# Four cross-attention and feed-forward layer pairs over sixteen blocks of tokens

A Trainium2 kernel in Tile, and a series of changes to it. Each change is traced through the code, then its result is given.

The kernel keeps sixteen 128-token blocks in SBUF as `k.x` and runs the entries of `LAYERS` over them, whose gated results are added to `k.x`. TensorE does the projections and transposes into PSUM. ScalarE and VectorE evacuate and normalize, GpSimd does masks, powers and indirect DMAs, and the SP queue loads weights. `l0_xattn` routes rows to experts and writes their outputs to DRAM, and `l0_returned` gathers two rows per token back; meanwhile `k.gather` fills `k.pe` column by column and `turn_positions` transposes and scales it four columns at a time. Most layers are software pipelines unrolled in Python, with tiles that share a tag taking turns in a fixed number of slots. The framework derives the waits from recorded reads and writes of tiles and from the dependencies that `behind` adds, and a tile's slot passes on only after the tile's last access.

## The inputs

The reference program's inputs, by name, type and shape:

~~~text
x: float32 [16, 128, 128]
ctx_1024: float32 [16, 128, 128]
itok_SxS2_0_2016: int32 [128, 128]
g_xattn: float32 [4]
g_ffn: float32 [4]
L0_xattn_Wg: float32 [128, 8]
L0_xattn_bg: float32 [8]
L0_xattn_W1: float32 [8, 128, 512]
L0_xattn_b1: float32 [8, 512]
L0_xattn_W2: float32 [8, 512, 128]
L0_xattn_b2: float32 [8, 128]
L0_ffn_w1: float32 [512, 128]
L0_ffn_b1: float32 [512]
L0_ffn_w2: float32 [128, 512]
L0_ffn_b2: float32 [128]
L1_xattn_Wq: float32 [128, 128]
L1_xattn_Wk: float32 [128, 128]
L1_xattn_Wv: float32 [128, 128]
L1_xattn_Wo: float32 [128, 128]
L1_ffn_sel_w: float32 [1024, 128]
L1_ffn_sel_b: float32 [1024]
L1_ffn_comp_w: float32 [8, 128, 128]
L1_ffn_comp_b: float32 [8, 128]
L2_xattn_igate_w: float32 [8, 384]
L2_xattn_igate_b: float32 [8]
L2_xattn_fgate_w: float32 [8, 384]
L2_xattn_fgate_b: float32 [8]
L2_xattn_rpe: float32 [2017, 128]
L2_xattn_ln_w: float32 [128]
L2_xattn_ln_b: float32 [128]
L2_ffn_router_w: float32 [8, 128]
L2_ffn_w1: float32 [8, 128, 512]
L2_ffn_b1: float32 [8, 512]
L2_ffn_w2: float32 [8, 512, 128]
L2_ffn_b2: float32 [8, 128]
L3_xattn_Wq: float32 [128, 128]
L3_xattn_Wk: float32 [128, 128]
L3_xattn_Wv: float32 [128, 128]
L3_xattn_gru_wi: float32 [384, 128]
L3_xattn_gru_wh: float32 [384, 128]
L3_xattn_gru_bi: float32 [384]
L3_xattn_gru_bh: float32 [384]
L3_xattn_slot_norm_w: float32 [128]
L3_xattn_input_norm_w: float32 [128]
L3_ffn_W1: float32 [512, 128]
L3_ffn_b1: float32 [512]
L3_ffn_W2: float32 [128, 512]
L3_ffn_b2: float32 [128]
~~~

## The kernel

This version passes the check below. Parts that the changes do not touch are left out, as marked.

~~~python
from contextlib import ExitStack
import concourse.bass as bass
import concourse.tile as tile
from concourse import mybir
from concourse.masks import make_identity
from concourse._compat import with_exitstack
F32 = mybir.dt.float32
BF16 = mybir.dt.bfloat16
F16 = mybir.dt.float16
FP8 = mybir.dt.float8e4
I32 = mybir.dt.int32
U32 = mybir.dt.uint32
AF = mybir.ActivationFunctionType
ALU = mybir.AluOpType
AX = mybir.AxisListType
P = 128
NB = 16
NJ = 4
BJ = NB // NJ
N = BJ * P
NE = 8
NF = 4
class Kernel:
    def __init__(self, ctx, tc, a):
        self.tc, self.nc, self.a = tc, tc.nc, a
        pool = lambda name, bufs, **kw: ctx.enter_context(tc.tile_pool(name=name, bufs=bufs, **kw))
        self.const = pool("const", 1)
        self.wts = pool("weights", 1)
        self.work = pool("work", 2)
        self.small = pool("small", 3)
        self.psum_stack = ctx.enter_context(ExitStack())
        self.banks(mm=4, tr=2, acc=2)
        self.dram = pool("dram", 1, space=bass.MemoryType.DRAM)
        self.turn = 0
        self.positions_stack = ctx.enter_context(ExitStack())
        self.positions = self.positions_stack.enter_context(tc.tile_pool(name="positions", bufs=1, side="right"))
    def banks(self, **bufs):
        self.bufs = bufs
        self.psum_stack.close()
        self.psum = self.psum_stack.enter_context(self.tc.tile_pool(name="psum", bufs=1, space=bass.MemoryType.PSUM))
    def ps(self, tag):
        tag = tag if tag in self.bufs else "bank"
        return self.psum.tile([P, 512], F32, tag=tag, name=f"ps_{tag}", bufs=self.bufs[tag])
    def w2k(self, name):
        return self.work.tile([P, 512], F32, tag="w2k", name=name, bufs=13)
    def sq(self, name, dtype=F32):
        return self.small.tile([P, P], dtype, tag="sq", name=name, bufs=14)
    def sm(self, shape, name, dtype=F32, bufs=None):
        return self.small.tile(list(shape), dtype, tag=name, name=name, bufs=bufs)
    def copy(self, out, in_):
        self.turn ^= 1
        if self.turn:
            self.nc.scalar.copy(out, in_)
        else:
            self.nc.vector.tensor_copy(out, in_)
    def mm(self, out, lhsT, rhs, start=True, stop=True):
        self.nc.tensor.matmul(out, lhsT, rhs, start=start, stop=stop)
    def transpose(self, out, in_):
        n = in_.shape[0]
        self.nc.tensor.transpose(out, in_, self.ident[:n, :n])
    def load(self, name, shape, pattern=None, tag=None, **kw):
        t = self.wts.tile(list(shape), F32, tag=tag or name, name=f"sb_{name}")
        src = self.a[name]
        if pattern:
            src = src.rearrange(pattern, **kw)
        self.nc.sync.dma_start(out=t, in_=src)
        return t
    def load_rows(self, name, n, tag=None):
        t = self.wts.tile([P, n], F32, tag=tag or name, name=f"sb_{name}")
        self.nc.sync.dma_start(out=t, in_=self.a[name].partition_broadcast(P))
        return t
    def constants(self):
        nc, const = self.nc, self.const
        self.ident = const.tile([P, P], F32, name="ident")
        make_identity(nc, self.ident)
        self.ones = const.tile([P, P], F32, name="ones")
        nc.vector.memset(self.ones, 1.0)
        self.tri = const.tile([P, P], F32, name="tri")
# ... lines 79 to 84 left out
        self.half = const.tile([P, 2], F32, name="half")
        nc.gpsimd.affine_select(
            out=self.half[:, 0:1], in_=self.ones[:, 0:1], pattern=[[0, 1]], compare_op=ALU.is_ge, fill=0.0,
            base=63, channel_multiplier=-1,
        )
        nc.gpsimd.affine_select(
            out=self.half[:, 1:2], in_=self.ones[:, 0:1], pattern=[[0, 1]], compare_op=ALU.is_ge, fill=0.0,
            base=-64, channel_multiplier=1,
        )
        self.iota = const.tile([P, P], F32, name="iota")
        nc.gpsimd.iota(self.iota, pattern=[[1, P]], base=0, channel_multiplier=0, allow_small_or_imprecise_dtypes=True)
        self.desc8 = const.tile([P, 8], F32, name="desc8")
        nc.gpsimd.iota(
            self.desc8, pattern=[[-1, 8]], base=8, channel_multiplier=0, allow_small_or_imprecise_dtypes=True
        )
    def head_mask(self, width, n):
        nc = self.nc
        every = self.const.tile([P, P // width], F32, name=f"every{width}x{n}")
# ... lines 103 to 110 left out
        mask = self.const.tile([P, n], F32, name=f"mask{width}x{n}")
        nc.vector.tensor_reduce(mask, every.rearrange("p (g h) -> p h g", h=n), AX.X, ALU.add)
        return mask
    def neg_half(self, pool, n):
        t = pool.tile([P, n], F32, name="neg_half")
        self.nc.gpsimd.memset(t, -0.5)
        return t
    def layernorm(self, j, keep=None, twice=False, pow=None):
        nc = self.nc
        st = self.sm([P, BJ, 6], "ln_st")
        mv = self.sm([P, BJ, 2], "ln_mv")
        for i in range(BJ):
            nc.vector.bn_stats(st[:, i, :], self.x[:, BJ * j + i, :])
            nc.vector.bn_aggr(mv[:, i, :], st[:, i, :])
        rs = self.sm([P, BJ], "ln_rs")
        if pow is None:
            self.rsqrt(rs, mv[:, :, 1], 1e-5)
        else:
            nc.vector.tensor_scalar(rs, mv[:, :, 1], 1e-5, None, ALU.add)
            nc.gpsimd.tensor_tensor(rs, rs, pow, ALU.pow)
        xn = keep if keep is not None else self.w2k("xn").rearrange("p (b d) -> p b d", b=BJ)
        for i in range(BJ):
            nc.vector.tensor_scalar(
                xn[:, i, :], self.x[:, BJ * j + i, :], mv[:, i, 0:1], rs[:, i : i + 1], ALU.subtract, ALU.mult
            )
        pt = self.ps("tr")
        for i in range(BJ):
            self.transpose(pt[:, i * P : (i + 1) * P], xn[:, i, :])
        if twice:
            nc.scalar.activation(self.chunk(self.xnT, j), pt, AF.Copy, scale=2.0)
        else:
            self.copy(self.chunk(self.xnT, j), pt)
        return xn
    def normed_rows(self, j, half):
        nc = self.nc
        st = self.sm([P, BJ, 6], "ln_st")
# ... lines 147 to 151 left out
        nc.vector.tensor_scalar(rs, mv[:, :, 1], 1e-5, None, ALU.add)
        nc.gpsimd.tensor_tensor(rs, rs, half, ALU.pow)
        xn = self.w2k("xn").rearrange("p (b d) -> p b d", b=BJ)
        done = [
            nc.vector.tensor_scalar(
                xn[:, i, :], self.x[:, BJ * j + i, :], mv[:, i, 0:1], rs[:, i : i + 1], ALU.subtract, ALU.mult
            )
            for i in range(BJ)
        ]
        return xn, done[1::2]
    def behind(self, dma, after):
        self.tc.add_manual_dep(
            dma.ins, after.ins.name,
            mybir.DependencyInfo(mybir.DependencyClass.Sync, mybir.DependencyReason.SCHED_ONLY),
            reason="gathers are spread",
        )
    def rsqrt(self, out, in_, eps):
        nc = self.nc
        nc.vector.tensor_scalar(out, in_, eps, None, ALU.add)
        nc.scalar.activation(out, out, AF.Sqrt)
        nc.vector.reciprocal(out, out)
    def chunk(self, t, j):
        return t[:, BJ * j : BJ * (j + 1), :].rearrange("p b t -> p (b t)")
    def add(self, b, out, gate):
        self.nc.vector.scalar_tensor_tensor(
            self.x[:, b, :], out, self.gate[:, gate : gate + 1], self.x[:, b, :], ALU.mult, ALU.add
        )
    def add_chunk(self, j, out, gate):
        x = self.chunk(self.x, j)
        self.nc.vector.scalar_tensor_tensor(x, out, self.gate[:, gate : gate + 1], x, ALU.mult, ALU.add)
def bc(ap, shape):
    return ap.to_broadcast(list(shape))
def pipeline(n, *stages):
    kept = {}
    for t in range(n + max(lag for _, lag in stages)):
        for s, (fn, lag) in enumerate(stages):
            u = t - lag
            if 0 <= u < n:
                kept[u, s] = fn(u, kept.pop((u, s - 1))) if s else fn(u)
def l0_xattn(k):
    nc = k.nc
    NBLK = 2 * NB + NE - 1
    M = 1.5 * 2.0**23
    wg = k.load("L0_xattn_Wg", [P, NE])
    bg = k.load_rows("L0_xattn_bg", NE)
    b2 = k.wts.tile([P, NE, P], F32, name="l0_b2")
    nc.sync.dma_start(out=b2.rearrange("p e d -> p (e d)"), in_=k.a["L0_xattn_b2"].rearrange("e d -> (e d)").partition_broadcast(P))
    w2 = k.load("L0_xattn_W2", [P, NE, NF * P], "e p f -> p e f", tag="w16b")
    half = k.neg_half(k.const, BJ)
    along = k.const.tile([P, P], BF16, name="l0_along")
    nc.vector.tensor_copy(along, k.iota)
    down = k.const.tile([P, 1], F32, name="l0_down")
    nc.gpsimd.iota(down, pattern=[[0, 1]], base=0, channel_multiplier=1, allow_small_or_imprecise_dtypes=True)
    on = k.const.tile([P, NE, NB], F32, name="l0_on")
    nc.vector.memset(on, 1.0)
    nc.vector.memset(on[:, :, 0:1], 0.0)
    rows_d = k.dram.tile([NB * P, P], F32, name="l0_rows_d")
    for j in range(NJ):
        xn, done = k.normed_rows(j, half)
        for d in done:
            k.gather(d)
        nc.sync.dma_start(out=rows_d[N * j : N * (j + 1)].rearrange("(b t) d -> t b d", b=BJ), in_=xn)
    lg = k.ps("mm")[:, : NB * NE].rearrange("p (b e) -> p b e", b=NB)
# ... lines 215 to 255 left out
    nc.vector.tensor_tensor(
        picked, hot, bc(place.rearrange("p (b e) -> p b e", b=NB).unsqueeze(2), [P, NB, 2, NE]), ALU.mult
    )
    row = k.sm([P, 2 * NB], "l0_row", bufs=1)
    nc.vector.tensor_reduce(row, picked.rearrange("p b i e -> p (b i) e"), AX.X, ALU.add)
    block, off = k.sm([P, 2 * NB], "l0_block", bufs=1), k.sm([P, 2 * NB], "l0_off", bufs=1)
    nc.vector.tensor_scalar(block, row, 1.0 / P, -63.5 / P, ALU.mult, ALU.add)
    nc.vector.tensor_scalar(block, block, M, None, ALU.add)
    nc.vector.tensor_scalar(block, block, -M, None, ALU.add)
    nc.vector.scalar_tensor_tensor(off, block, -float(P), row, ALU.mult, ALU.add)
    blockb = k.sm([P, 2 * NB], "l0_blockb", BF16, bufs=1)
    nc.vector.tensor_copy(blockb, block)
    of = k.work.tile([P, 2 * NB, 2, NBLK], BF16, tag="l0_of", name="l0_of", bufs=1)
    nc.vector.tensor_tensor(
        of[:, :, 1], bc(along[:, 0:NBLK].unsqueeze(1), [P, 2 * NB, NBLK]), bc(blockb.unsqueeze(2), [P, 2 * NB, NBLK]),
        ALU.is_equal,
    )
    for i in range(2):
        nc.vector.tensor_tensor(
            of[:, i::2, 0], of[:, i::2, 1], bc(along[:, 0:NB].unsqueeze(2), [P, NB, NBLK]), ALU.mult
        )
    nc.vector.tensor_scalar(of[:, :, 1], of[:, :, 1], down, None, ALU.mult)
    pn = k.ps("mm")[: 2 * NBLK, :P]
    for n in range(2 * NB):
        if n % NB == 0:
            os = k.work.tile([P, NB, P], BF16, tag="w4k", name="l0_o", bufs=3)
        done = nc.vector.tensor_scalar(os[:, n % NB, :], along, off[:, n : n + 1], None, ALU.is_equal)
        k.mm(pn, of[:, n].rearrange("p c n -> p (c n)"), os[:, n % NB, :], start=n == 0, stop=n == 2 * NB - 1)
        if n % 4 == 3:
            k.gather(done)
    tokT = k.sq("l0_tokT")[: 2 * NBLK, :]
    nc.vector.tensor_copy(tokT, pn)
    pt = k.ps("tr")[:, : 2 * NBLK]
    k.transpose(pt, tokT)
    tok2 = k.sm([P, NBLK], "l0_tok2", bufs=1)
    nc.vector.tensor_scalar(tok2, pt[:, 0:NBLK], float(P), None, ALU.mult)
    tok = k.sm([P, NBLK], "l0_tok", I32, bufs=1)
    nc.vector.tensor_tensor(tok, tok2, pt[:, NBLK:], ALU.add)
    ended = k.w2k("l0_ended")[:, : NBLK * NE].rearrange("p (n e) -> p n e", e=NE)
    nc.vector.tensor_tensor(
        ended, bc(k.iota[:, 0:NBLK].unsqueeze(2), [P, NBLK, NE]), bc(ends.unsqueeze(1), [P, NBLK, NE]), ALU.is_ge
    )
    whose = k.sm([P, NBLK], "l0_whose", bufs=1)
    nc.vector.tensor_reduce(whose, ended, AX.X, ALU.add)
    expert = k.sm([P, NBLK], "l0_expert", I32, bufs=1)
    nc.vector.tensor_scalar(expert, whose, float(NE - 1), None, ALU.min)
    k.l0_rows = rows = k.sm([P, 2 * NB], "l0_rows", I32, bufs=1)
# ... lines 303 to 312 left out
    DEPTH = 7
    w1 = k.wts.tile([P, DEPTH, 512 + NF], F32, tag="w16a", name="l0_w1")
    known = "clamped to the number of experts on the chip"
    numbers = []
    STEP = 13
    for n in range(0, NBLK, STEP):
        _, v = nc.values_load_multi_w_load_instructions(
            expert[0:1, n : n + STEP], [mybir.EngineType.SP, mybir.EngineType.Activation, mybir.EngineType.DVE],
# ... lines 321 to 324 left out
    out_d = k.dram.tile([NBLK * P, P], F32, name="l0_out_d")
    k.l0_out_d = out_d
    def fetched(n):
        xs = k.small.tile([P, P], F32, tag="l0_xs", name="l0_xs", bufs=4)
# ... lines 329 to 337 left out
    def turned(n, args):
        xs, first = args
        pt = k.ps("tr")[:, :P]
        k.transpose(pt, xs)
        xT = k.sq("l0_xT")
        nc.scalar.copy(xT, pt)
        second = k.w2k("l0_w2")
        nc.scalar.copy(second, w2[:, bass.ds(numbers[n], 1), :].rearrange("p e f -> p (e f)"))
        return xT, first, second
    def hidden(n, args):
        xT, first, second = args
        ph, h = k.ps("mm"), k.w2k("l0_h")
        for f in range(NF):
            cols = slice(f * P, (f + 1) * P)
            k.mm(ph[:, cols], first[:, cols], xT)
        for f in range(NF):
            cols = slice(f * P, (f + 1) * P)
            bias = first[:, 512 + f : 513 + f]
            if f:
                nc.vector.tensor_scalar(h[:, cols], ph[:, cols], bias, 0.0, ALU.add, ALU.max)
            else:
                nc.scalar.activation(h[:, cols], ph[:, cols], AF.Relu, bias=bias)
        return h, second
    def output(n, args):
        h, second = args
        py = k.ps("acc")[:, :P]
        for f in range(NF):
            cols = slice(f * P, (f + 1) * P)
            k.mm(py, h[:, cols], second[:, cols], start=f == 0, stop=f == NF - 1)
        y = k.sq("l0_y")
        done = nc.vector.tensor_tensor(
            y, py, b2[:, bass.ds(numbers[n], 1), :].rearrange("p e d -> p (e d)"), ALU.add
        )
        nc.sync.dma_start(out=out_d[n * P : (n + 1) * P], in_=y)
        if n % 3 == 2:
            k.gather(done)
    pipeline(NBLK, (fetched, 0), (turned, 4), (hidden, 5), (output, 6))
def l0_returned(k, b):
    nc = k.nc
    for i in range(2):
        y = k.small.tile([P, P], F32, tag="l0_xs", name="l0_back", bufs=4)
        dma = nc.gpsimd.indirect_dma_start(
            out=y, out_offset=None, in_=k.l0_out_d,
            in_offset=bass.IndirectOffsetOnAxis(ap=k.l0_rows[:, 2 * b + i : 2 * b + i + 1].bitcast(U32), axis=0),
        )
        if len(k.l0_added) > 1:
            k.behind(dma, k.l0_added[-2])
        k.l0_added.append(
            nc.vector.scalar_tensor_tensor(
                k.x[:, b, :], y, k.l0_w[:, b, i : i + 1], k.x[:, b, :], ALU.mult, ALU.add
            )
        )
def l0_ffn(k):
    nc = k.nc
    w1 = k.load("L0_ffn_w1T", [P, 512], tag="ffn_w1")
    b1 = k.load("L0_ffn_b1T", [P, NF])
    w2 = k.load("L0_ffn_w2T", [P, NF, P], "(c p) d -> p c d", tag="ffn_w2", p=P)
    b2 = k.load_rows("L0_ffn_b2", P, tag="ffn_b2")
    wq, bq = k.wts.tile([P, NF, P], FP8, name="l0_wq"), k.wts.tile([P, P], F16, name="l0_bq")
    nc.vector.tensor_copy(wq, w2, saturate=False)
    nc.vector.tensor_copy(bq, b2)
    k.l0_added = []
    for b in range(BJ):
        l0_returned(k, b)
    def hidden(j):
        k.layernorm(j)
        hq = k.work.tile([P, NF, N], FP8, tag="w4k", name="l0f_q", bufs=3)
        for f in range(NF):
            ph = k.ps("mm")
            k.mm(ph, w1[:, f * P : (f + 1) * P], k.chunk(k.xnT, j))
            nc.scalar.activation(hq[:, f, :], ph, AF.Relu, bias=b1[:, f : f + 1], saturate=False)
            if j + 1 < NJ:
                l0_returned(k, BJ * (j + 1) + f)
            if j and f % 2:
                turn_positions(k, 2 * (j - 1) + f // 2)
        return hq
    def output(j, hq):
        py = k.ps("acc")
        for i in range(BJ):
            for f in range(NF):
                k.mm(
                    py[:, i * P : (i + 1) * P], hq[:, f, i * P : (i + 1) * P], wq[:, f, :],
                    start=f == 0, stop=f == NF - 1,
                )
        y = k.work.tile([P, N], F16, tag="w2k", name="l0f_y", bufs=13)
        nc.vector.tensor_tensor(
            y.rearrange("p (b d) -> p b d", b=BJ), py.rearrange("p (b d) -> p b d", b=BJ),
            bc(bq.unsqueeze(1), [P, BJ, P]), ALU.add,
        )
        k.add_chunk(j, y, 4)
    pipeline(NJ, (hidden, 0), (output, 1))
def l1_xattn(k):
    nc = k.nc
    k.banks(bank=8)
    H, DH, G = 16, 8, 4
    scale = DH**-0.5
    wq, wk, wv, wo = (k.load(f"L1_xattn_W{n}T", [P, P], tag=f"W{n}") for n in "qkvo")
    by_h = lambda t: t.rearrange("p (h s) -> p h s", h=4)
    neg = k.const.tile([P, 4], F32, name="l1_neg")
    nc.gpsimd.memset(neg, -1.0)
    for g in range(G):
        rows = neg[32 * g : 32 * g + 32, :]
        nc.gpsimd.affine_select(
            out=rows, in_=rows, pattern=[[-2, 4]], compare_op=ALU.is_ge, fill=0.0, base=0, channel_multiplier=1
        )
        nc.gpsimd.affine_select(
            out=rows, in_=rows, pattern=[[2, 4]], compare_op=ALU.is_ge, fill=0.0, base=1, channel_multiplier=-1
        )
    odd = k.const.tile([P, P], F32, name="l1_odd")
# ... lines 447 to 449 left out
    sel = k.const.tile([P, P], F32, name="l1_sel")
    nc.vector.tensor_copy(sel[:, 0:64], bc(odd[:, 0:1], [P, 64]))
    nc.vector.tensor_scalar(sel[:, 64:P], sel[:, 0:64], -1.0, 1.0, ALU.mult, ALU.add)
    tops = [k.const.tile([P, P], F32, name=f"l1_top{n}") for n in range(3)]
    for t in tops:
        nc.vector.memset(t, 0.0)
    two = k.wts.tile([P, 2, BJ, H, 32], F32, tag="w16b", name="l1_v")
    vs = [two[:, n] for n in range(2)]
    for v in vs:
        nc.gpsimd.memset(v, 0.0)
        nc.gpsimd.memset(v[0:64, :, :, DH : DH + 1], 1.0)
        nc.gpsimd.memset(v[64:P, :, :, 2 * DH + 1 : 2 * DH + 2], 1.0)
    qkT = {}
    def project(j):
        k.layernorm(j)
        qkT[j] = (k.w2k("l1_qT"), k.w2k("l1_kT"))
        for out, w, src in zip(qkT[j], (wq, wk), (k.xnT, k.ctxT)):
            pq = k.ps("mm")
            k.mm(pq, w, k.chunk(src, j))
            nc.scalar.copy(out, pq)
    def project_values(j):
        pv = k.ps("mm")
        for i in range(BJ):
            k.mm(pv[:, i * P : (i + 1) * P], k.ctxT[:, BJ * j + i, :], wv)
        pv4 = pv.rearrange("p (b h d) -> p b h d", b=BJ, h=H)
        nc.scalar.copy(vs[j % 2][0:64, :, :, 0:DH], pv4[0:64])
        nc.scalar.activation(vs[j % 2][64:P, :, :, DH + 1 : 2 * DH + 1], pv4[64:P], AF.Copy, scale=2.0)
    def masked(b):
        j, i = divmod(b, BJ)
        out = []
        for name, src in zip(("l1_qz", "l1_kz"), qkT[j]):
            z = k.w2k(name)
            nc.gpsimd.tensor_tensor(
                by_h(z), bc(src[:, i * P : (i + 1) * P].unsqueeze(1), [P, 4, P]), bc(k.hm8x4.unsqueeze(2), [P, 4, P]),
                ALU.mult,
            )
            out.append(z)
        return out
    def queries(b):
        if b == 0:
            project(0)
            project_values(0)
        if b % BJ == 2 and b // BJ + 1 < NJ:
            project(b // BJ + 1)
        if b % BJ == 3 and b // BJ + 1 < NJ:
            project_values(b // BJ + 1)
        return masked(b)
    def maxima(b, qk):
        qz, kz = qk
        j, i = divmod(b, BJ)
        top = tops[b % 3]
        ss = [k.ps("mm") for _ in range(G)]
        for g in range(G):
            rows = slice(32 * g, 32 * g + 32)
            k.mm(ss[g], qkT[j][0][rows, i * P : (i + 1) * P], kz[rows, :])
        for g in range(G):
            done = nc.vector.tensor_reduce(
                top[:, 32 * g : 32 * g + 8], ss[g].rearrange("p (n s) -> p n s", n=8), AX.X, ALU.max
            )
        k.gather(done)
        return qz, top
    def turned(b, qt):
        qz, top = qt
        pt = k.ps("tr")[:, :P]
        k.transpose(pt, top)
        t = k.sq("l1_topT")
        nc.scalar.copy(t, pt)
        mz = k.w2k("l1_mz")
        nc.gpsimd.tensor_tensor(
            by_h(mz), bc(t.unsqueeze(1), [P, 4, P]), bc(neg.unsqueeze(2), [P, 4, P]), ALU.mult
        )
        return qz, mz
    def weights(b, qm):
        qz, mz = qm
        j, i = divmod(b, BJ)
        ss = [k.ps("mm") for _ in range(G)]
        for n in range(2):
            for g in range(G):
                rows = slice(32 * g, 32 * g + 32)
                if n == 0:
                    k.mm(ss[g], qkT[j][1][rows, i * P : (i + 1) * P], qz[rows, :], stop=False)
                else:
                    k.mm(ss[g], sel[rows, :], mz[rows, :], start=False)
        out = []
# ... lines 534 to 538 left out
    def values(b, ws):
        j, i = divmod(b, BJ)
        po = k.ps("acc")
        for g in range(G):
# ... lines 543 to 550 left out
    def normed(b, oT):
# ... lines 552 to 558 left out
        for c in range(2):
            done = nc.vector.tensor_tensor(
                y[:, c * P : (c + 1) * P].rearrange("p (h d) -> p h d", h=H), o[:, c, :, 0:DH],
                bc(r[:, c].unsqueeze(2), [P, H, DH]), ALU.mult,
            )
        k.gather(done)
        return y
    def output(b, y):
        pt = k.ps("tr")[:, :P]
        for c in range(2):
            k.mm(pt, y[:, c * P : (c + 1) * P], k.ident, start=c == 0, stop=c == 1)
        yT = k.sq("l1_yT")
        nc.scalar.copy(yT, pt)
        return yT
    def projected(b, yT):
        pz = k.ps("acc")[:, :P]
        k.mm(pz, yT, wo)
        k.add(b, pz, 1)
# ... lines 577 to 584 left out
    for t in range(NB + 6):
        for fn, lag in stages:
            b = t - lag
            if 0 <= b < NB:
                args = (state.pop((after[fn], b)),) if fn in after else ()
                state[fn, b] = fn(b, *args)
def l1_ffn(k):
    nc = k.nc
    C = 8
    w = k.wts.tile([P, 2, C, P], F32, tag="w16a", name="l1f_w")
# ... lines 595 to 598 left out
    places = [
        k.wts.tile([P, C, N], F32, tag="w16b", name="l1f_odd"),
# ... lines 601 to 603 left out
    def logits(j, c):
        if c == 0:
            tops[j] = k.w2k("l1f_top")
        l, top = places[j % 2][:, c, :], tops[j]
        pl = k.ps("mm")
        k.mm(pl, sw[:, c, :], k.chunk(k.xnT, j))
        nc.scalar.activation(l, pl, AF.Identity, bias=sb[:, c : c + 1])
        if c == 0:
            done = nc.vector.tensor_scalar(top, pl, sb[:, c : c + 1], None, ALU.add)
        else:
            done = nc.vector.scalar_tensor_tensor(top, pl, sb[:, c : c + 1], top, ALU.add, ALU.max)
        k.gather(done)
    def chosen(j, c):
        d = places[j % 2][:, c, :]
        nc.gpsimd.tensor_tensor(d, d, tops[j], ALU.subtract)
        es[c] = e = k.w2k("l1f_e")
        nc.scalar.activation(e, d, AF.Exp)
        pc = k.ps("mm")
        k.mm(pc, cw[:, c, :], k.chunk(k.xnT, j))
        nc.scalar.activation(pc, pc, AF.Identity, bias=cb[:, c : c + 1])
        if c < C - 1:
            nc.vector.copy_predicated(pc, d.bitcast(U32), bests[j])
        bests[j] = pc
        if c % 2 == 0:
            nc.gpsimd.tensor_tensor(e, e, es[c + 1], ALU.add)
            if c == C - 2:
                tots[j] = k.ps("acc")
            k.mm(tots[j], k.ident, e, start=c == C - 2, stop=c == 0)
    def finished(j):
        r, f = k.w2k("l1f_r"), k.w2k("l1f_f")
        nc.vector.reciprocal(r, tots[j])
        nc.vector.tensor_scalar(f, r, -1.0, 1.0, ALU.mult, ALU.add)
        nc.gpsimd.tensor_tensor(f, f, r, ALU.add)
        y = k.w2k("l1f_y")
        nc.vector.tensor_tensor(y, bests[j], f, ALU.mult)
        return y
    def output(j, y):
        pt = k.ps("tr")
        for i in range(BJ):
            k.transpose(pt[:, i * P : (i + 1) * P], y[:, i * P : (i + 1) * P])
        k.add_chunk(j, pt, 5)
    k.layernorm(0)
    ys = {}
    for j in range(NJ + 1):
        for c in range(C):
            if j < NJ:
                logits(j, c)
            if j:
                chosen(j - 1, C - 1 - c)
            n, now = divmod(C * j + c - 3, 3)
            if 0 <= n <= P // 8 - 6 and not now:
                turn_positions(k, n + 6)
            if c == 3 and j + 1 < NJ:
                k.layernorm(j + 1)
            if c == 3 and j > 1:
                output(j - 2, ys.pop(j - 2))
        if j:
            ys[j - 1] = finished(j - 1)
    output(NJ - 1, ys.pop(NJ - 1))
    k.banks(mm=4, tr=2, acc=2)
def gather_positions(k):
    nc = k.nc
    G = P // 2 + 1
    at = k.const.tile([P, G], I32, name="itokT")
    nc.gpsimd.dma_start(out=at, in_=k.a["itokT"])
    k.pe = k.positions.tile([P, P, P], F32, name="pe")
    k.gathers = list(range(G))
    def gather(after):
        if k.gathers:
            g = k.gathers.pop(0)
            dma = nc.gpsimd.indirect_dma_start(
                out=k.pe[:, g if g < G - 1 else P - 1, :], out_offset=None, in_=k.a["L2_xattn_rpe"],
                in_offset=bass.IndirectOffsetOnAxis(ap=at[:, g : g + 1].bitcast(U32), axis=0),
            )
            k.behind(dma, after)
    k.gather = gather
def turn_positions(k, n):
    at = k.pe[:, 4 * n : 4 * n + 4, :] if n < P // 8 else k.pe[:, P - 1 : P, :]
    pt = k.ps("tr")
    width = at.shape[1] * P
    for i in range(at.shape[1]):
        k.transpose(pt[:, i * P : (i + 1) * P], at[:, i, :])
    k.nc.scalar.activation(at.rearrange("p v d -> p (v d)"), pt[:, :width], AF.Copy, scale=4.0)
def l2_xattn(k):
    nc = k.nc
    H, DH, G = 8, 16, 4
    gw = k.wts.tile([P, 3, 2 * H], F32, tag="l2_gw", name="l2_gw")
    gb = k.wts.tile([P, 2 * H], F32, tag="l2_gb", name="l2_gb")
# ... lines 692 to 698 left out
    nc.gpsimd.tensor_scalar(lnb, lnb, k.gate[:, 2:3], None, ALU.mult)
    half = k.neg_half(k.positions, 2 * H)
    own = k.positions.tile([P, 2], F32, name="l2_own")
    nc.vector.tensor_reduce(own, k.hm16x8.rearrange("p (g h) -> p h g", h=2), AX.X, ALU.add)
# ... lines 703 to 707 left out
    nc.vector.tensor_add(centre, centre, k.ident)
    for j in range(NJ):
        k.layernorm(j, pow=half[:, :BJ])
    vx = k.wts.tile([P, NB, H, 32], F32, tag="w16b", name="l2_vx")
    nc.gpsimd.memset(vx[:, :, :, DH:], 0.0)
    nc.gpsimd.memset(vx[:, :, :, DH : DH + 1], 1.0)
    def centred(j):
        pv = k.ps("acc")
        for i in range(BJ):
            k.mm(pv[:, i * P : (i + 1) * P], k.ctxT[:, BJ * j + i, :], centre)
        nc.scalar.copy(
            vx[:, BJ * j : BJ * (j + 1), :, 0:DH].rearrange("p b h d -> p (b h) d"),
            pv.rearrange("p (n d) -> p n d", d=DH),
        )
    sq = k.sq
    g, low = sq("l2_g"), sq("l2_low")
    gm_d = k.dram.tile([P, P], F32, name="l2_gm_d")
# ... lines 725 to 769 left out
    quarter = k.positions.tile([P, H], F32, name="l2_quarter")
    nc.vector.tensor_scalar(quarter, k.hm16x8, 0.25, None, ALU.mult)
    def queries(n):
        q = k.work.tile([P, 2, 4, H, NB], F32, tag="w4k", name="l2_qz", bufs=3)
        for c, v in enumerate((4 * n, 123 - 4 * n)):
            (nc.gpsimd if c else nc.vector).tensor_tensor(
                q[:, c], bc(by_v[:, v : v + 4, :].unsqueeze(2), [P, 4, H, NB]),
                bc(quarter.unsqueeze(1).unsqueeze(3), [P, 4, H, NB]), ALU.mult,
            )
        return q
# ... lines 780 to 798 left out
    def biased(j):
        x = k.x[:, BJ * j : BJ * (j + 1), :]
        nc.gpsimd.tensor_tensor(x, x, bc(lnb.unsqueeze(1), [P, BJ, P]), ALU.add)
# ... lines 802 to 836 left out
    def scores(u, cms):
        q = k.positions.tile([P, 2, 2, P], F32, tag="l2_q2", name="l2_q2", bufs=2)
# ... lines 839 to 857 left out
    def values(u, cs):
# ... lines 859 to 865 left out
        oT = k.positions.tile([P, 512], F32, tag="l2_oT", name="l2_oT", bufs=1)
# ... lines 867 to 871 left out
    def normed(u, pt):
# ... lines 873 to 877 left out
        t = k.positions.tile([P, n, DH], F32, tag="l2_t", name="l2_t", bufs=2)
# ... lines 879 to 888 left out
    def added(u, args):
        t, y, ss, over_d = args
        nc.vector.tensor_tensor(t, y, over_d(ss), ALU.mult)
        tb = t.rearrange("p (b h) d -> p b (h d)", b=2)
        x = k.x[:, 2 * u : 2 * u + 2, :]
        nc.vector.tensor_tensor(tb, tb, bc(lnw.unsqueeze(1), [P, 2, P]), ALU.mult)
        nc.vector.tensor_tensor(x, x, tb, ALU.add)
    pipeline(NB // 2, (decays, 0), (scores, 1), (values, 2), (normed, 2), (added, 3))
    k.positions_stack.close()
def l2_ffn(k):
    nc = k.nc
    CAP = max(1, int(P * 2.0 / NE) + 1)
    W = NE * CAP
    HB = NB // 2
    NK, WK = 3, W // 3
    k.l3_stack = ExitStack()
    k.l3_pool = k.l3_stack.enter_context(k.tc.tile_pool(name="l3_in", bufs=1, side="right"))
    stack = ExitStack()
    big = stack.enter_context(k.tc.tile_pool(name="l2f", bufs=1, side="right"))
# ... lines 908 to 912 left out
    xn = big.tile([P, NB, P], F32, name="l2f_xn")
# ... lines 914 to 958 left out
    def one_hot(b):
        o = k.w2k("l2f_o")[:, :W]
        nc.vector.tensor_tensor(o.rearrange("p (e c) -> p e c", e=NE), of_b(slot, b), slots, ALU.is_equal)
        return o
    tok = big.tile([P, NE, NB, CAP], F32, name="l2f_tok")
    def gather(b, o):
        pg = k.ps("mm")[:, :W]
        k.mm(pg, xn[:, b, :], o)
        k.copy(tok[:, :, b, :], pg.rearrange("p (e c) -> p e c", e=NE))
    pipeline(NB, (one_hot, 0), (gather, 1))
    y = big.tile([P, NB, NE, CAP], F32, name="l2f_y")
    n = HB * CAP
    def hidden(u):
        e, half = divmod(u, 2)
        src = tok[:, e, HB * half : HB * (half + 1), :].rearrange("p b c -> p (b c)")
        hs = []
        for f in range(NF):
            ph, h = k.ps("mm")[:, :n], k.w2k("l2f_h")[:, :n]
            k.mm(ph, w1[:, e, f * P : (f + 1) * P], src)
            nc.scalar.activation(h, ph, AF.Gelu, bias=b1[:, e * NF + f : e * NF + f + 1])
            hs.append(h)
        return hs
    def output(u, hs):
        e, half = divmod(u, 2)
        py = k.ps("acc")[:, :n]
        for f in range(NF):
            k.mm(py, w2[:, e * NF + f, :], hs[f], start=f == 0, stop=f == NF - 1)
        nc.vector.tensor_scalar(
            y[:, HB * half : HB * (half + 1), e, :], py.rearrange("p (b c) -> p b c", b=HB), b2[:, e : e + 1],
            None, ALU.add,
        )
    pipeline(2 * NE, (hidden, 0), (output, 1))
    def gated(b):
        o = one_hot(b)
        o3 = o.rearrange("p (e c) -> p e c", e=NE)
        nc.gpsimd.tensor_tensor(o3, o3, of_b(scf, b), ALU.mult)
        return o
    def turned(b, o):
        out = []
        for src in (o, y[:, b].rearrange("p e c -> p (e c)")):
            pt = k.ps("tr")
            for n in range(NK):
                k.transpose(pt[:WK, n * P : (n + 1) * P], src[:, n * WK : (n + 1) * WK])
            t = k.w2k("l2f_t")
            k.copy(t[:WK, : NK * P], pt[:WK, : NK * P])
            out.append(t)
        return out
    def scatter(b, ts):
        po = k.ps("acc")[:, :P]
        for n in range(NK):
            cols = slice(n * P, (n + 1) * P)
            k.mm(po, ts[0][:WK, cols], ts[1][:WK, cols], start=n == 0, stop=n == NK - 1)
        k.add(b, po, 6)
    pipeline(NB, (gated, 0), (turned, 1), (scatter, 2))
    stack.close()
def l3_inputs(k):
# ... lines 1015 to 1025 left out
    k.l3_rs = rs = pool.tile([P, NB], F32, name="l3_rs")
    k.l3_k = pool.tile([P, NJ, N], F32, name="l3_k")
    k.l3_v = pool.tile([P, NB, P + 1], F32, name="l3_v")
# ... lines 1029 to 1045 left out
def l3_xattn(k):
# ... lines 1047 to 1049 left out
    pool = stack.enter_context(k.tc.tile_pool(name="l3", bufs=2, side="right"))
    once = stack.enter_context(k.tc.tile_pool(name="l3_once", bufs=1, side="right"))
    w2k = lambda name: pool.tile([P, N], F32, tag=name, name=name)
# ... lines 1053 to 1055 left out
    bg = once.tile([P, 3], F32, name="l3_bg")
# ... lines 1057 to 1062 left out
    gate = once.tile([P, 1], F32, name="l3_gate")
# ... lines 1064 to 1068 left out
    def turn(out, src):
        for i in range(BJ):
            k.transpose(out[:, cols(i)], src[:, cols(i)])
# ... lines 1072 to 1080 left out
    def first(j):
        xn = k.layernorm(j, twice=True, pow=half).rearrange("p b d -> p (b d)")
        return scaled(xn, 1e-6)
    def normed(u):
        pt = k.ps("tr")
        turn(pt, state(u))
        return scaled(pt, 4e-6)
    def turned(sn):
        pt, snT = k.ps("tr"), w2k("l3_snT")
        turn(pt, sn)
        nc.vector.tensor_copy(snT, pt)
        return snT
    def attend(u, snT):
# ... lines 1094 to 1109 left out
        v = pool.tile([P, BJ, P + 1], F32, tag="l3_vs", name="l3_vs")
# ... lines 1111 to 1114 left out
    def updates(u, sev):
# ... lines 1116 to 1129 left out
        return up
    def hidden(u):
        pg = [k.ps(n) for n in "rzn"]
        for n, p in enumerate(pg):
            k.mm(p, wh[:, cols(n)], state(u), stop=n == 2)
        nc.scalar.activation(pg[2], pg[2], AF.Identity, bias=bg[:, 2:3])
        return pg
    def turned_up(up):
        pt, upT = k.ps("tr"), w2k("l3_upT")
        turn(pt, up)
        nc.scalar.copy(upT, pt)
        return upT
# ... lines 1142 to 1156 left out
    def next_state(u, znk):
        z, n, keep = znk
        nc.vector.scalar_tensor_tensor(n, z, 1.0, n, ALU.add, ALU.mult)
        nc.vector.scalar_tensor_tensor(state(u), keep, -0.5, n, ALU.mult, ALU.add)
    def last(j):
        pt = k.ps("tr")
        turn(pt, state(j))
        x = k.chunk(k.x, j)
        nc.vector.scalar_tensor_tensor(x, pt, gate, x, ALU.mult, ALU.add)
    U = 3 * NJ
    sn, at, ups, hid = {}, {}, {}, {}
    for t in range(-1, U + 3):
        a, b, c, d = t + 1, t - 1, t - 2, t - 3
        late = None
        if 0 <= d < U:
            late = gates(d, ups.pop(d), hid.pop(d))
        if 0 <= b < U:
            snT = turned(sn.pop(b))
        if 0 <= c < U:
            up = updates(c, at.pop(c))
        if late:
            next_state(d, late)
        if 0 <= c < U:
            hid[c] = hidden(c)
        if 0 <= b < U:
            at[b] = attend(b, snT)
        if 0 <= c < U:
            ups[c] = turned_up(up)
        if a < NJ:
            sn[a] = first(a)
        elif a < U:
            sn[a] = normed(a)
        elif a - U < NJ:
            last(a - U)
    stack.close()
    k.l3_stack.close()
    k.banks(mm=4, tr=2, acc=2)
def l3_ffn(k):
    nc = k.nc
    b1 = k.load("L3_ffn_b1T", [P, NF])
    b2 = k.load_rows("L3_ffn_b2", P, tag="ffn_b2")
    def ternary(w):
        tot = k.sm([P, 1], "l3f_tot")
        nc.vector.tensor_reduce(tot, w, AX.X, ALU.add, apply_absolute_value=True)
        pm = k.ps("mm")[:, 0:1]
        k.mm(pm, k.ones, tot)
# ... lines 1203 to 1212 left out
    ternary(w2.rearrange("p c d -> p (c d)"))
    def hidden(j):
        k.layernorm(j)
        hs = []
        for f in range(NF):
            ph, h = k.ps("mm"), k.w2k("l3f_h")
            k.mm(ph, w1[:, f * P : (f + 1) * P], k.chunk(k.xnT, j))
            nc.scalar.activation(h, ph, AF.Gelu, bias=b1[:, f : f + 1])
            hs.append(h)
        return hs
    def output(j, hs):
        py = k.ps("acc")
        for i in range(BJ):
            for f in range(NF):
                k.mm(
                    py[:, i * P : (i + 1) * P], hs[f][:, i * P : (i + 1) * P], w2[:, f, :],
                    start=f == 0, stop=f == NF - 1,
                )
        y = k.w2k("l3f_y")
        nc.vector.tensor_tensor(
            y.rearrange("p (b d) -> p b d", b=BJ), py.rearrange("p (b d) -> p b d", b=BJ),
            bc(b2.unsqueeze(1), [P, BJ, P]), ALU.add,
        )
        k.add_chunk(j, y, 7)
    pipeline(NJ, (hidden, 0), (output, 1))
LAYERS = [l0_xattn, l0_ffn, l1_xattn, l1_ffn, l2_xattn, l2_ffn, l3_xattn, l3_ffn]
@with_exitstack
def kernel_body(ctx: ExitStack, tc: tile.TileContext, a: dict, out: bass.AP):
    nc = tc.nc
    k = Kernel(ctx, tc, a)
    k.constants()
    k.x = k.const.tile([P, NB, P], F32, name="x")
    k.xnT = k.const.tile([P, NB, P], F32, name="xnT")
    k.ctxT = k.const.tile([P, NB, P], F32, name="ctxT")
    nc.sync.dma_start(out=k.ctxT, in_=a["ctxT"])
    for j in range(NJ):
        nc.scalar.dma_start(
            out=k.x[:, BJ * j : BJ * (j + 1), :], in_=a["x"][BJ * j : BJ * (j + 1)].rearrange("b t d -> t b d")
        )
    k.gate = k.const.tile([P, 8], F32, name="gate")
    nc.sync.dma_start(out=k.gate[:, 0:4], in_=a["g_xattn"].partition_broadcast(P))
    nc.sync.dma_start(out=k.gate[:, 4:8], in_=a["g_ffn"].partition_broadcast(P))
    nc.scalar.activation(k.gate, k.gate, AF.Tanh)
    gather_positions(k)
    for layer in LAYERS:
        layer(k)
    for j in range(NJ):
        nc.sync.dma_start(
            out=out[BJ * j : BJ * (j + 1)].rearrange("b t d -> t b d"), in_=k.x[:, BJ * j : BJ * (j + 1), :]
        )
def laid_out(inputs):
    import numpy as np
    a = {n: np.asarray(v) for n, v in inputs.items()}
    cols = lambda v: v.reshape(-1, P).T
    ctx = a.pop("ctx_1024")
    a["ctx"] = ctx
    a["ctxT"] = ctx.transpose(2, 0, 1)
    w1, b1 = a.pop("L0_xattn_W1"), a.pop("L0_xattn_b1")
    a["L0_xattn_w1b"] = np.concatenate([w1, b1.reshape(NE, NF, P).transpose(0, 2, 1)], axis=2)
    a["L0_xattn_W2"] = a["L0_xattn_W2"].reshape(NE, NF, P, P).transpose(0, 2, 1, 3).reshape(NE, P, NF * P)
    for n in ("L0_ffn_w1", "L0_ffn_w2"):
        a[n + "T"] = a.pop(n).T
    a["L0_ffn_b1T"] = cols(a.pop("L0_ffn_b1"))
    for n in "qkvo":
        a[f"L1_xattn_W{n}T"] = a.pop(f"L1_xattn_W{n}").T
    a["L1_ffn_sel_wT"] = a.pop("L1_ffn_sel_w").reshape(P, -1, P).transpose(2, 1, 0)
    a["L1_ffn_comp_wT"] = a.pop("L1_ffn_comp_w").transpose(2, 0, 1)
    a["L1_ffn_sel_bT"] = a.pop("L1_ffn_sel_b").reshape(P, -1)
    a["L1_ffn_comp_bT"] = a.pop("L1_ffn_comp_b").T
    itok = a.pop("itok_SxS2_0_2016")
    rows = [np.concatenate([itok[g, : g + 1], itok[P - 2 - g, : P - 1 - g]]) for g in range(P // 2)]
    a["itokT"] = np.stack(rows + [itok[P - 1]], axis=1)
    for n in "if":
        a[f"L2_xattn_{n}gate_wT"] = a.pop(f"L2_xattn_{n}gate_w").T
    a["L2_ffn_router_wT"] = a.pop("L2_ffn_router_w").T
    for n in (
        "L2_ffn_b1", "L3_xattn_gru_bi", "L3_xattn_gru_bh", "L3_xattn_slot_norm_w", "L3_xattn_input_norm_w",
        "L3_ffn_b1",
    ):
        a[n + "T"] = cols(a.pop(n))
    for n in (
        "L2_ffn_b2", "L3_xattn_Wv", "L3_xattn_gru_wi", "L3_xattn_gru_wh", "L3_ffn_W1",
        "L3_ffn_W2",
    ):
        a[n + "T"] = a.pop(n).T
    return {n: np.ascontiguousarray(v) for n, v in a.items()}
def kernel(**inputs):
    import numpy as np
    import concourse.bacc as bacc
    from concourse.bass_utils import run_bass_kernel_spmd
    nc = bacc.Bacc("TRN2", target_bir_lowering=False, num_devices=1)
    arrays, aps = {}, {}
    for name, v in laid_out(inputs).items():
        arrays[f"in_{name}"] = v
        aps[name] = nc.dram_tensor(f"in_{name}", v.shape, mybir.dt.from_np(v.dtype), kind="ExternalInput").ap()
    out = nc.dram_tensor("out_0", (NB, P, P), F32, kind="ExternalOutput").ap()
    with tile.TileContext(nc, schedule_with_timeline_sim=True) as tc:
        kernel_body(tc, aps, out)
    r = run_bass_kernel_spmd(nc, [arrays], core_ids=[0])
    return r.results[0]["out_0"]
~~~

## The check

Each version is built for the chip and then run in the instruction-level simulator with its race detector on. The run must end, and the outputs must be finite and agree with the reference within bounds. A version can fail by a data race (a PSUM bank conflict among them), a semaphore race, a deadlock, NaN or inf, wrong values, a read of memory that it has not written, or a refusal by the build. The simulator fills memory that was never written with NaN and refuses most reads of bytes that still belong to an earlier tile. Tile gives a tile its slot at its first write; tiles of one tag take their slots in the order in which the code first writes them, while other ready work may be reordered; a deadlock over slots is found when the kernel is built.

## Change 1, to the kernel above

~~~diff
--- before.py
+++ after.py
@@ -265,7 +265,7 @@
     nc.vector.scalar_tensor_tensor(off, block, -float(P), row, ALU.mult, ALU.add)
     blockb = k.sm([P, 2 * NB], "l0_blockb", BF16, bufs=1)
     nc.vector.tensor_copy(blockb, block)
-    of = k.work.tile([P, 2 * NB, 2, NBLK], BF16, tag="l0_of", name="l0_of", bufs=1)
+    of = k.wts.tile([P, 2 * NB, 2, NBLK], BF16, tag="w16a", name="l0_of")
     nc.vector.tensor_tensor(
         of[:, :, 1], bc(along[:, 0:NBLK].unsqueeze(1), [P, 2 * NB, NBLK]), bc(blockb.unsqueeze(2), [P, 2 * NB, NBLK]),
         ALU.is_equal,
~~~

The one-hot tile `of` moves from its own `l0_of` slot in the work pool to the weights pool under tag `w16a`, which `l0_w1` also uses. Two things are to be checked: whether the last matmul into `pn` that reads `of` comes before the first write of `l0_w1`, and whether no earlier tile of tag `w16a` is still needed when `of` is first written.

`of` holds 32 x 2 x 39 BF16 values, 4,992 bytes per partition, and `l0_w1` holds 7 x 516 x 4 = 14,448, so the shared slot does not grow for `of`. Pool `weights` has one slot per tag. The last reader of `of` is the matmul into `pn` at n = 31, and `w1 = k.wts.tile(` stands below that loop. `l0_w1` gets the slot at its first write, which waits for every access to `of`. The matmuls need `of`, `os` and the `pn` bank, nothing that `l0_w1` supplies, so the wait closes no circle.

`l0_xattn` is first in `LAYERS`. The loads at its head use tag `w16b` or tags of their own, while `l0_w1` and `l1f_w`, which take `w16a`, come below `of`. Slots of a tag go out in code order, so `of` is served ahead of both. Its contents are complete: `of[:, :, 1]` is written whole, and `of[:, i::2, 0]` for i = 0 and 1 covers all 32 entries before the first matmul reads them.

Verdict: it passes the check.

Result: the version passed the check.

## Change 2, to the kernel above

This one passes the check and is taken as given; a later change starts from it.

~~~diff
--- before.py
+++ after.py
@@ -459,7 +459,7 @@
         nc.gpsimd.memset(v, 0.0)
         nc.gpsimd.memset(v[0:64, :, :, DH : DH + 1], 1.0)
         nc.gpsimd.memset(v[64:P, :, :, 2 * DH + 1 : 2 * DH + 2], 1.0)
-    qkT = {}
+    qkT, hq = {}, {}
     def project(j):
         k.layernorm(j)
         qkT[j] = (k.w2k("l1_qT"), k.w2k("l1_kT"))
~~~

## Change 3, on top of change 2

~~~diff
--- before.py
+++ after.py
@@ -42,7 +42,7 @@
         tag = tag if tag in self.bufs else "bank"
         return self.psum.tile([P, 512], F32, tag=tag, name=f"ps_{tag}", bufs=self.bufs[tag])
     def w2k(self, name):
-        return self.work.tile([P, 512], F32, tag="w2k", name=name, bufs=13)
+        return self.work.tile([P, 512], F32, tag="w2k", name=name, bufs=15)
     def sq(self, name, dtype=F32):
         return self.small.tile([P, P], dtype, tag="sq", name=name, bufs=14)
     def sm(self, shape, name, dtype=F32, bufs=None):
@@ -265,7 +265,7 @@
     nc.vector.scalar_tensor_tensor(off, block, -float(P), row, ALU.mult, ALU.add)
     blockb = k.sm([P, 2 * NB], "l0_blockb", BF16, bufs=1)
     nc.vector.tensor_copy(blockb, block)
-    of = k.work.tile([P, 2 * NB, 2, NBLK], BF16, tag="l0_of", name="l0_of", bufs=1)
+    of = k.wts.tile([P, 2 * NB, 2, NBLK], BF16, tag="w16a", name="l0_of")
     nc.vector.tensor_tensor(
         of[:, :, 1], bc(along[:, 0:NBLK].unsqueeze(1), [P, 2 * NB, NBLK]), bc(blockb.unsqueeze(2), [P, 2 * NB, NBLK]),
         ALU.is_equal,
@@ -406,10 +406,6 @@
             ph = k.ps("mm")
             k.mm(ph, w1[:, f * P : (f + 1) * P], k.chunk(k.xnT, j))
             nc.scalar.activation(hq[:, f, :], ph, AF.Relu, bias=b1[:, f : f + 1], saturate=False)
-            if j + 1 < NJ:
-                l0_returned(k, BJ * (j + 1) + f)
-            if j and f % 2:
-                turn_positions(k, 2 * (j - 1) + f // 2)
         return hq
     def output(j, hq):
         py = k.ps("acc")
@@ -419,16 +415,15 @@
                     py[:, i * P : (i + 1) * P], hq[:, f, i * P : (i + 1) * P], wq[:, f, :],
                     start=f == 0, stop=f == NF - 1,
                 )
-        y = k.work.tile([P, N], F16, tag="w2k", name="l0f_y", bufs=13)
+        y = k.work.tile([P, N], F16, tag="w2k", name="l0f_y", bufs=15)
         nc.vector.tensor_tensor(
             y.rearrange("p (b d) -> p b d", b=BJ), py.rearrange("p (b d) -> p b d", b=BJ),
             bc(bq.unsqueeze(1), [P, BJ, P]), ALU.add,
         )
         k.add_chunk(j, y, 4)
-    pipeline(NJ, (hidden, 0), (output, 1))
-def l1_xattn(k):
+    return hidden, output
+def l1_xattn(k, ffn):
     nc = k.nc
-    k.banks(bank=8)
     H, DH, G = 16, 8, 4
     scale = DH**-0.5
     wq, wk, wv, wo = (k.load(f"L1_xattn_W{n}T", [P, P], tag=f"W{n}") for n in "qkvo")
@@ -486,13 +481,22 @@
             out.append(z)
         return out
     def queries(b):
+        j, i = divmod(b, BJ)
         if b == 0:
+            ffn[1](0, ffn[0](0))
             project(0)
             project_values(0)
-        if b % BJ == 2 and b // BJ + 1 < NJ:
-            project(b // BJ + 1)
-        if b % BJ == 3 and b // BJ + 1 < NJ:
-            project_values(b // BJ + 1)
+        if b < NB - 2 * BJ:
+            l0_returned(k, 2 * BJ + b)
+        if j + 1 < NJ:
+            if i == 0:
+                hq[0] = ffn[0](j + 1)
+            if i == 1:
+                ffn[1](j + 1, hq.pop(0))
+            if i == 2:
+                project(j + 1)
+            if i == 3:
+                project_values(j + 1)
         return masked(b)
     def maxima(b, qk):
         qz, kz = qk
@@ -506,7 +510,8 @@
             done = nc.vector.tensor_reduce(
                 top[:, 32 * g : 32 * g + 8], ss[g].rearrange("p (n s) -> p n s", n=8), AX.X, ALU.max
             )
-        k.gather(done)
+        if b >= NB // 2:
+            k.gather(done)
         return qz, top
     def turned(b, qt):
         qz, top = qt
@@ -650,9 +655,9 @@
                 logits(j, c)
             if j:
                 chosen(j - 1, C - 1 - c)
-            n, now = divmod(C * j + c - 3, 3)
-            if 0 <= n <= P // 8 - 6 and not now:
-                turn_positions(k, n + 6)
+            n, now = divmod(C * j + c - 5, 3)
+            if 0 <= n <= P // 8 - 7 and not now:
+                turn_positions(k, n + 7)
             if c == 3 and j + 1 < NJ:
                 k.layernorm(j + 1)
             if c == 3 and j > 1:
@@ -1235,7 +1240,9 @@
         )
         k.add_chunk(j, y, 7)
     pipeline(NJ, (hidden, 0), (output, 1))
-LAYERS = [l0_xattn, l0_ffn, l1_xattn, l1_ffn, l2_xattn, l2_ffn, l3_xattn, l3_ffn]
+def l0_ffn_l1_xattn(k):
+    l1_xattn(k, l0_ffn(k))
+LAYERS = [l0_xattn, l0_ffn_l1_xattn, l1_ffn, l2_xattn, l2_ffn, l3_xattn, l3_ffn]
 @with_exitstack
 def kernel_body(ctx: ExitStack, tc: tile.TileContext, a: dict, out: bass.AP):
     nc = tc.nc
~~~

The `l0_ffn` chunks move into `l1_xattn`'s `queries`, `of` moves to tag `w16a`, `w2k` gets 15 slots, and `banks(bank=8)` is removed. Two things are to be checked: whether `l0_returned` runs exactly once for every block before that block's `ffn[0]` call, and whether `turn_positions` runs exactly once for every group of `k.pe` before `l2_xattn`.

In `l0_ffn` the loop `for b in range(BJ):` returns blocks 0 to 3, and `hidden` no longer calls `l0_returned`. The other call is in `queries`: `if b < NB - 2 * BJ:` admits b = 0 to 7, and `l0_returned(k, 2 * BJ + b)` then returns blocks 8 to 15. That is 12 of 16 blocks. `ffn[0](1)`, called at b = 0, normalizes blocks 4 to 7, to which neither weighted expert row has been added. Those four blocks of `k.x` lose the whole mixture term, and every later layer builds on them.

`turn_positions(k, n + 7)` in `l1_ffn` runs for n = 0 to 9, since `P // 8 - 7` is 9, which covers groups 7 to 16. The calls in `hidden` for the low groups are gone. Groups 0 to 6, columns 0 to 27 of `k.pe`, reach `l2_xattn` gathered but neither transposed nor scaled by 4.0.

This second fault enters only in the third layer pair, after `k.x` is already wrong. All bytes involved were written, so the output is finite and wrong.

Verdict: it gives wrong values.

Result: the version gave wrong values.

~~~text
output 0 (16, 128, 128): relative error 1.897e-01 (under 2e-2 is asked for); farthest at (6, 116, 60): -264.65277099609375 for -46.23200225830078
~~~

## Change 4, on top of change 1

~~~diff
--- before.py
+++ after.py
@@ -42,7 +42,7 @@
         tag = tag if tag in self.bufs else "bank"
         return self.psum.tile([P, 512], F32, tag=tag, name=f"ps_{tag}", bufs=self.bufs[tag])
     def w2k(self, name):
-        return self.work.tile([P, 512], F32, tag="w2k", name=name, bufs=13)
+        return self.work.tile([P, 512], F32, tag="w2k", name=name, bufs=15)
     def sq(self, name, dtype=F32):
         return self.small.tile([P, P], dtype, tag="sq", name=name, bufs=14)
     def sm(self, shape, name, dtype=F32, bufs=None):
@@ -397,8 +397,11 @@
     nc.vector.tensor_copy(wq, w2, saturate=False)
     nc.vector.tensor_copy(bq, b2)
     k.l0_added = []
-    for b in range(BJ):
+    k.banks(bank=8)
+    for b in range(2 * BJ):
         l0_returned(k, b)
+    for n in range(7):
+        turn_positions(k, n)
     def hidden(j):
         k.layernorm(j)
         hq = k.work.tile([P, NF, N], FP8, tag="w4k", name="l0f_q", bufs=3)
@@ -406,10 +409,6 @@
             ph = k.ps("mm")
             k.mm(ph, w1[:, f * P : (f + 1) * P], k.chunk(k.xnT, j))
             nc.scalar.activation(hq[:, f, :], ph, AF.Relu, bias=b1[:, f : f + 1], saturate=False)
-            if j + 1 < NJ:
-                l0_returned(k, BJ * (j + 1) + f)
-            if j and f % 2:
-                turn_positions(k, 2 * (j - 1) + f // 2)
         return hq
     def output(j, hq):
         py = k.ps("acc")
@@ -419,16 +418,15 @@
                     py[:, i * P : (i + 1) * P], hq[:, f, i * P : (i + 1) * P], wq[:, f, :],
                     start=f == 0, stop=f == NF - 1,
                 )
-        y = k.work.tile([P, N], F16, tag="w2k", name="l0f_y", bufs=13)
+        y = k.work.tile([P, N], F16, tag="w2k", name="l0f_y", bufs=15)
         nc.vector.tensor_tensor(
             y.rearrange("p (b d) -> p b d", b=BJ), py.rearrange("p (b d) -> p b d", b=BJ),
             bc(bq.unsqueeze(1), [P, BJ, P]), ALU.add,
         )
         k.add_chunk(j, y, 4)
-    pipeline(NJ, (hidden, 0), (output, 1))
-def l1_xattn(k):
+    return hidden, output
+def l1_xattn(k, ffn):
     nc = k.nc
-    k.banks(bank=8)
     H, DH, G = 16, 8, 4
     scale = DH**-0.5
     wq, wk, wv, wo = (k.load(f"L1_xattn_W{n}T", [P, P], tag=f"W{n}") for n in "qkvo")
@@ -459,7 +457,7 @@
         nc.gpsimd.memset(v, 0.0)
         nc.gpsimd.memset(v[0:64, :, :, DH : DH + 1], 1.0)
         nc.gpsimd.memset(v[64:P, :, :, 2 * DH + 1 : 2 * DH + 2], 1.0)
-    qkT = {}
+    qkT, hq = {}, {}
     def project(j):
         k.layernorm(j)
         qkT[j] = (k.w2k("l1_qT"), k.w2k("l1_kT"))
@@ -486,13 +484,22 @@
             out.append(z)
         return out
     def queries(b):
+        j, i = divmod(b, BJ)
         if b == 0:
+            ffn[1](0, ffn[0](0))
             project(0)
             project_values(0)
-        if b % BJ == 2 and b // BJ + 1 < NJ:
-            project(b // BJ + 1)
-        if b % BJ == 3 and b // BJ + 1 < NJ:
-            project_values(b // BJ + 1)
+        if b < NB - 2 * BJ:
+            l0_returned(k, 2 * BJ + b)
+        if j + 1 < NJ:
+            if i == 0:
+                hq[0] = ffn[0](j + 1)
+            if i == 1:
+                ffn[1](j + 1, hq.pop(0))
+            if i == 2:
+                project(j + 1)
+            if i == 3:
+                project_values(j + 1)
         return masked(b)
     def maxima(b, qk):
         qz, kz = qk
@@ -506,7 +513,8 @@
             done = nc.vector.tensor_reduce(
                 top[:, 32 * g : 32 * g + 8], ss[g].rearrange("p (n s) -> p n s", n=8), AX.X, ALU.max
             )
-        k.gather(done)
+        if b >= NB // 2:
+            k.gather(done)
         return qz, top
     def turned(b, qt):
         qz, top = qt
@@ -650,9 +658,9 @@
                 logits(j, c)
             if j:
                 chosen(j - 1, C - 1 - c)
-            n, now = divmod(C * j + c - 3, 3)
-            if 0 <= n <= P // 8 - 6 and not now:
-                turn_positions(k, n + 6)
+            n, now = divmod(C * j + c - 5, 3)
+            if 0 <= n <= P // 8 - 7 and not now:
+                turn_positions(k, n + 7)
             if c == 3 and j + 1 < NJ:
                 k.layernorm(j + 1)
             if c == 3 and j > 1:
@@ -1235,7 +1243,9 @@
         )
         k.add_chunk(j, y, 7)
     pipeline(NJ, (hidden, 0), (output, 1))
-LAYERS = [l0_xattn, l0_ffn, l1_xattn, l1_ffn, l2_xattn, l2_ffn, l3_xattn, l3_ffn]
+def l0_ffn_l1_xattn(k):
+    l1_xattn(k, l0_ffn(k))
+LAYERS = [l0_xattn, l0_ffn_l1_xattn, l1_ffn, l2_xattn, l2_ffn, l3_xattn, l3_ffn]
 @with_exitstack
 def kernel_body(ctx: ExitStack, tc: tile.TileContext, a: dict, out: bass.AP):
     nc = tc.nc
~~~

The `l0_ffn` chunks move into `l1_xattn`'s `queries`, with row returns and position turns rescheduled, `banks(bank=8)` called earlier and `w2k` given 15 slots. Two things are to be checked: whether every block has its `l0_returned` additions in `k.x` before its `ffn[0]` call, and whether the 15 `w2k` slots serve the merged order of first writes without a circular wait.

`for b in range(2 * BJ):` returns blocks 0 to 7 before any stage, and `l0_returned(k, 2 * BJ + b)` returns blocks 8 to 15 in `queries(0)` to `queries(7)`, each once. `ffn[0](0)` and `ffn[0](1)` run at b = 0 on blocks 0 to 7. `ffn[0](2)` at b = 4 needs blocks 8 to 11, added at b = 0 to 3; `ffn[0](3)` at b = 8 needs 12 to 15, added at b = 4 to 7. These reads of `k.x` follow the writes as recorded dependencies.

All PSUM tiles share tag `bank` in code order, so a waiting `xn` holds up its `pt` and every later bank. The version it starts from places the `xn` of `project` at `b % BJ == 2` with 13 slots, so at most 12 tiles are then held for later code. `ffn[0]` at `i == 0` and `l0f_y` at `i == 1` stand up to two blocks earlier, where the tiles made per block are no more numerous and at most one more `l1_qT` and `l1_kT` pair is unfinished: 14. The fifteenth slot serves `xn` and `l0f_y`, so no circle forms. The two added slots take 4,096 bytes per partition, less than the 4,992 that `of` left free in the work pool. Groups 0 to 6 of `k.pe` are turned in `l0_ffn`, after 29 `k.gather` calls in `l0_xattn`, and groups 7 to 16 in `l1_ffn`, so each is turned once.

Verdict: it passes the check.

Result: the version passed the check.

## Change 5, on top of change 4

~~~diff
--- before.py
+++ after.py
@@ -42,7 +42,7 @@
         tag = tag if tag in self.bufs else "bank"
         return self.psum.tile([P, 512], F32, tag=tag, name=f"ps_{tag}", bufs=self.bufs[tag])
     def w2k(self, name):
-        return self.work.tile([P, 512], F32, tag="w2k", name=name, bufs=15)
+        return self.work.tile([P, 512], F32, tag="w2k", name=name, bufs=16)
     def sq(self, name, dtype=F32):
         return self.small.tile([P, P], dtype, tag="sq", name=name, bufs=14)
     def sm(self, shape, name, dtype=F32, bufs=None):
@@ -197,7 +197,7 @@
     b2 = k.wts.tile([P, NE, P], F32, name="l0_b2")
     nc.sync.dma_start(out=b2.rearrange("p e d -> p (e d)"), in_=k.a["L0_xattn_b2"].rearrange("e d -> (e d)").partition_broadcast(P))
     w2 = k.load("L0_xattn_W2", [P, NE, NF * P], "e p f -> p e f", tag="w16b")
-    half = k.neg_half(k.const, BJ)
+    k.half4 = half = k.neg_half(k.const, BJ)
     along = k.const.tile([P, P], BF16, name="l0_along")
     nc.vector.tensor_copy(along, k.iota)
     down = k.const.tile([P, 1], F32, name="l0_down")
@@ -403,12 +403,16 @@
     for n in range(7):
         turn_positions(k, n)
     def hidden(j):
-        k.layernorm(j)
+        k.layernorm(j, pow=k.half4 if j else None)
         hq = k.work.tile([P, NF, N], FP8, tag="w4k", name="l0f_q", bufs=3)
         for f in range(NF):
             ph = k.ps("mm")
             k.mm(ph, w1[:, f * P : (f + 1) * P], k.chunk(k.xnT, j))
             nc.scalar.activation(hq[:, f, :], ph, AF.Relu, bias=b1[:, f : f + 1], saturate=False)
+            if j + 1 < NJ:
+                l0_returned(k, BJ * (j + 1) + f)
+            if j and f % 2:
+                turn_positions(k, 2 * (j - 1) + f // 2)
         return hq
     def output(j, hq):
         py = k.ps("acc")
@@ -418,7 +422,7 @@
                     py[:, i * P : (i + 1) * P], hq[:, f, i * P : (i + 1) * P], wq[:, f, :],
                     start=f == 0, stop=f == NF - 1,
                 )
-        y = k.work.tile([P, N], F16, tag="w2k", name="l0f_y", bufs=15)
+        y = k.work.tile([P, N], F16, tag="w2k", name="l0f_y", bufs=16)
         nc.vector.tensor_tensor(
             y.rearrange("p (b d) -> p b d", b=BJ), py.rearrange("p (b d) -> p b d", b=BJ),
             bc(bq.unsqueeze(1), [P, BJ, P]), ALU.add,
@@ -459,7 +463,7 @@
         nc.gpsimd.memset(v[64:P, :, :, 2 * DH + 1 : 2 * DH + 2], 1.0)
     qkT, hq = {}, {}
     def project(j):
-        k.layernorm(j)
+        k.layernorm(j, pow=k.half4 if j else None)
         qkT[j] = (k.w2k("l1_qT"), k.w2k("l1_kT"))
         for out, w, src in zip(qkT[j], (wq, wk), (k.xnT, k.ctxT)):
             pq = k.ps("mm")
~~~

`w2k` gets 16 slots, most layernorms in the merged stage use `pow` with `k.half4`, and `hidden` again calls `l0_returned` and `turn_positions`. Two things are to be checked: whether each block's two expert rows are added to `k.x` exactly once, and whether each group of `k.pe` is transposed and scaled exactly once.

`for b in range(2 * BJ):` has already returned blocks 0 to 7, and `queries` returns block 8 + b for b = 0 to 7. The lines added to `hidden` call `l0_returned(k, BJ * (j + 1) + f)`, which means blocks 4 to 7 from j = 0, 8 to 11 from j = 1 and 12 to 15 from j = 2. `l0_returned` accumulates into `k.x[:, b, :]` with `ALU.mult, ALU.add`, so blocks 4 to 15 receive both expert rows twice. Block 12 shows the order: `queries(4)` returns it, then calls `ffn[0](2)`, which returns it again, and `ffn[0](3)` normalizes the sum at b = 8.

`l0_ffn` turns groups 0 to 6 before its chunks, and `l1_ffn` turns 7 to 16. The added `turn_positions(k, 2 * (j - 1) + f // 2)` turns groups 0 to 5 once more. It writes in place, so a second transpose restores the gathered orientation and the scale becomes 16.

That second fault reaches the result only through `l2_xattn`; the doubled rows are in `k.x` from the first layer pair on. Everything stays finite, and the values are wrong.

Verdict: it gives wrong values.

Result: the version gave wrong values.

~~~text
output 0 (16, 128, 128): relative error 2.884e-01 (under 2e-2 is asked for); farthest at (12, 50, 85): -160.9810028076172 for 72.59407043457031
~~~

## Change 6, on top of change 4

~~~diff
--- before.py
+++ after.py
@@ -1316,7 +1316,7 @@
         arrays[f"in_{name}"] = v
         aps[name] = nc.dram_tensor(f"in_{name}", v.shape, mybir.dt.from_np(v.dtype), kind="ExternalInput").ap()
     out = nc.dram_tensor("out_0", (NB, P, P), F32, kind="ExternalOutput").ap()
-    with tile.TileContext(nc, schedule_with_timeline_sim=True) as tc:
+    with tile.TileContext(nc) as tc:
         kernel_body(tc, aps, out)
     r = run_bass_kernel_spmd(nc, [arrays], core_ids=[0])
     return r.results[0]["out_0"]
~~~

The `TileContext` is built without `schedule_with_timeline_sim=True`, so the default scheduling orders the unchanged kernel body. Two things are to be checked: whether the 15 `w2k` slots are released without a circular wait in the order the default scheduling produces, and whether each `turn_positions` read of `k.pe` still waits for the indirect DMAs that fill it.

By its name, `schedule_with_timeline_sim` bears on the order of ready instructions; the body, its tags and its `behind` dependencies stay. First writes within `w2k` and within `bank` follow the code, so the k-th `w2k` tile needs only k − 15 earlier ones released. Running a ready instruction sooner therefore takes no slot from another and only brings releases forward. A circle would have to lie in the code's own order and counts, and with these the version it starts from builds.

`l0_xattn` calls `k.gather` 8 + 8 + 13 = 29 times, above the seven turns that read columns 0 to 27. `maxima` adds 8 calls and `normed` 16, and twelve `logits` calls bring the total to 65. Group 7 is turned after the sixth `logits` call, with 59 columns traced; the later groups follow every three steps.

Every turn thus stands below the DMAs that fill its columns. The recorded read-after-write becomes a wait for the full semaphore count, which the Trainium skill's page "DMA: Bandwidth & Descriptors" gives as the sign that all data landed.

Verdict: it passes the check.

Result: the version passed the check.
